# A change to a kernel

A Trainium2 kernel in raw Bass for eight cores. Each change is traced through the code before it is run; then its result is given, and at the end why.

## The inputs

From the reference program:

~~~python
kernel_name = 'mk_recurrent_d1_jaxref_r8_6a5a20'
~~~

The reference program's inputs, by name, type and shape, before any split over the cores:

~~~text
L0_attn_hidden_states: float32 [4, 1024, 256]
L0_attn_Wq: float32 [256, 2048]
L0_attn_bq: float32 [2048]
L0_attn_Wcmp: float32 [256, 1]
L0_attn_bcmp: float32 [1]
L0_attn_Wk: float32 [256, 128]
L0_attn_bk: float32 [128]
L0_attn_Wv: float32 [256, 128]
L0_attn_bv: float32 [128]
L0_attn_Wlk: float32 [256, 2048]
L0_attn_blk: float32 [2048]
L0_attn_Wlv: float32 [256, 2048]
L0_attn_blv: float32 [2048]
L0_attn_qn_w: float32 [128]
L0_attn_kn_w: float32 [128]
L0_attn_Wo: float32 [2048, 256]
L0_attn_bo: float32 [256]
L0_ffn_W1: float32 [1024, 256]
L0_ffn_W2: float32 [256, 1024]
L0_ffn_W3: float32 [1024, 256]
~~~

## The kernel

This version passes the check below. Parts that the changes do not touch are left out, as marked.

~~~python
from contextlib import ExitStack
import concourse.bass as bass
from concourse import mybir
F32, F16, BF16 = mybir.dt.float32, mybir.dt.float16, mybir.dt.bfloat16
ALU, ACT, AX = mybir.AluOpType, mybir.ActivationFunctionType, mybir.AxisListType
B, S, HID, NH, D, FF = 4, 1024, 256, 16, 128, 1024
CORES = 8
PARTS = CORES // B
P = 128
RATIO, TOPK = 4, 8
HALF = D // 4
ROT = 2 * HALF
KC = HID // P
# ... lines 14 to 25 left out
CHUNKS = tuple(-(-n // P) for n in SEEN)
MS = [sum(SEEN[i] - CUT[i] for i in range(t)) for t in range(QT + 1)]
FC = FF // P
W = 512
TILES = NH * QT
# ... lines 31 to 34 left out
LAG_EXP, LAG_SEL, LAG_SCALE, LAG_TURN, LAG_PV = 1, 2, 3, 4, 5
# ... lines 36 to 38 left out
FWHT_SCALE = float(FF) ** -0.5
# ... lines 40 to 46 left out
    return out, at
SM, SM_COLS = layout((("kw", D), ("qw", D), ("kws", ROT), ("qws", ROT), ("wcmp", HID), ("bcmp", 1), ("bk", D),
                      ("wkv", KC * 2 * D), ("bv", D), ("bo", HID), ("bvt", NH), ("qwt", 1), ("kwt", 1)))
CS, CS_COLS = layout((("ident", P), ("keep", P), ("next", P), ("group", CT), ("had", P), ("natural", C // P * C)))
BF, BF_COLS = layout((("ident", P), ("mask_l", 2 * 2 * P), ("mask_s", MS[QT])))
ET = C // P
TAB_K, TAB_E, TAB_Q = 0, KT, KT + ET
TAB = KT + ET + QT
def chain():
    out = []
    for q in range(QUADS):
        g, t = divmod(q, QT)
        if t == 0:
            out += [(KEY, g, 0, QT * q - 5), (KEY, g, 1, QT * q - 4)]
        else:
            out += [(KEY, g, t + 1, QT * q - 4)]
        out += [(QRY, g, t, QT * q - 2)]
    return out
CHAIN = chain()
UNIT = {c[0:3]: n for n, c in enumerate(CHAIN)}
AHEAD = {"project": 5, "square": 4, "rotate": 4, "sum": 3, "factor": 2, "scale": 1, "turn": 0}
VSTEP = (2, 3, 6, 10, 14)
SPLIT_HI = {(0, 0): -12, (0, 1): -11, (1, 0): -14, (1, 1): -13, (2, 0): -6, (2, 1): -5}
START, LAST = -1, TILES + LAG_PV + 1
PROJ, TURN, VAL, HAD, FFU, DOWN, WOUT = range(7)
# ... lines 72 to 80 stand in the diff
WARM = 22
def timetable():
    jobs = {m: [] for m in range(START, LAST)}
    for n, (_, _, _, ready) in enumerate(CHAIN):
        for kind, m in ((TURN, ready), (PROJ, ready - AHEAD["project"])):
            if m >= 0:
                jobs[m].append((kind, n))
    for g in range(NG):
        for j in range(KT):
            jobs[g * QT * HG + VSTEP[j]].append((VAL, g * KT + j))
    for m in jobs:
        jobs[m].sort(key=lambda j: (j[0] != TURN, j[0], j[1]))
# ... lines 93 to 104 stand in the diff
    ctx = ExitStack()
    with ctx:
        def sb(name, shape, dt):
            return ctx.enter_context(nc.sbuf_tensor(name, shape, dt))
        def bank(name):
            return ctx.enter_context(nc.psum_tensor(name, [P, W], F32))
        def sem(name):
            return ctx.enter_context(nc.semaphore(name))
        w2f = sb("w2f", [P, FC, HID], F32)
        wof = sb("wof", [P, NH, HID], F32)
        stg = [sb("stage0", [P, KC * FF], F32), sb("stage1", [P, KC * FF], F32)]
        w1f, w3f = (stg[n][:, :].rearrange("p (k f) -> p k f", k=KC) for n in range(2))
        xio = stg[0][:, 0:QT * HID].rearrange("p (t h) -> p t h", t=QT)
        f_z = stg[0][:, QT * HID:2 * QT * HID].rearrange("p (t h) -> p t h", t=QT)
        gate = stg[1][:, 0:QT * HID].rearrange("p (t h) -> p t h", t=QT)
        sums = sb("sums", [P, QT, HID], F32)
        sml = sb("sml", [P, SM_COLS], F32)
        cs = sb("cs", [P, CS_COLS], F32)
        mask_words = sb("mask_words", [P, BF_COLS // 2], F32)
        identb, mask_l, mask_s = (mask_words[:, :].bitcast(BF16)[:, a:b] for a, b in BF.values())
        mask_l = mask_l.rearrange("p (n k) -> p n k", n=2)
        ones_f = sb("ones_f", [P, P], F32)
        eps_c = sb("eps_c", [P, 3], F32)
        tabc, tabs = sb("tabc", [P, TAB, ROT], F32), sb("tabs", [P, TAB, ROT], F32)
        plain_w = sb("plain_w", [P, 1], F32)
# ... lines 130 to 152 left out
        also, _ = layout((("tables", (KT + ET + QT) * 3 * HALF), ("y", C), ("sq", C), ("t1", ET * ROT), ("t2", ET * ROT), ("r", ET),
                          ("s", ET)))
# ... lines 155 to 178 left out
        hid = sb("hid", [P, HALVES * FC, HW], F32)
        c_cv = hid[:, HALVES * FC - 1, :].rearrange(by_tile, e=ET)
        f_th = sb("f_th", [P, 2, HW], F32)
        f_a, f_g = sb("f_a", [P, HID], F32), sb("f_g", [P, HID], F32)
        def par(name, rows=slice(0, P)):
            a, b = SM[name]
            return sml[rows, a:b]
        def cst(name, rows=slice(0, P)):
            a, b = CS[name]
            return cs[rows, a:b]
        ident, keep, following = cst("ident"), cst("keep"), cst("next")
        natural = cst("natural").rearrange("p (e c) -> p e c", e=ET)
        wkv = par("wkv").rearrange("p (k d) -> p k d", k=KC)
        def over_heads(row, n=HG):
            return row.rearrange("p (o d) -> p o d", o=1).broadcast_to([P, n, row.shape[1]])
        def per_head(col, n=HG, width=D):
            return col.rearrange("p (h o) -> p h o", o=1).broadcast_to([P, n, width])
        J = [bank("proj0"), bank("proj1"), bank("proj2")]
        SC = [bank("score0"), bank("score1"), bank("score2")]
        T = bank("turn")
        X = bank("context")
        LG, WT = slice(0, RATIO * NT), slice(RATIO * NT, RATIO * NT + NT)
        late_in = sem("late_in")
        consts_in, small_in, tables_in, spread_in, masks_in = (
            sem("consts_in"), sem("small_in"), sem("tables_in"), sem("spread_in"), sem("masks_in"))
        x_in = [sem("x_in0"), sem("x_in1")]
        w_in = [sem("wq_in"), sem("wk_in"), sem("wv_in")]
        b_in = [sem("bq_in"), sem("bk_in")]
        w2_in, wo_in, xr_in, o_out = sem("w2_in"), sem("wo_in"), sem("xr_in"), sem("o_out")
        stage_in = [sem("stage_in%d" % i) for i in range(2)]
        set_done, tabk_ready, tabq_ready = sem("set_done"), sem("tabk_ready"), sem("tabq_ready")
        had_step, had_done = sem("had_step"), sem("had_done")
        plain_one, plain_done = sem("plain_one"), sem("plain_done")
        bv_done = sem("bv_done")
        ln_stats, ln_aggr, ln_log, ln_rstd, xn_rows = (
            sem("ln_stats"), sem("ln_aggr"), sem("ln_log"), sem("ln_rstd"), sem("xn_rows"))
        xt_done, xth_done, xtl_done = sem("xt_done"), sem("xth_done"), sem("xtl_done")
        xqt_done, xqh_done, xqf_done, xql_done = sem("xqt_done"), sem("xqh_done"), sem("xqf_done"), sem("xql_done")
        lg_done, lt_done, c_step, lw_sub, lw_exp, lw_done, wt_done, bd_done, ent_done, ent_copied = (
            sem("lg_done"), sem("lt_done"), sem("c_step"), sem("lw_sub"), sem("lw_exp"), sem("lw_done"),
            sem("wt_done"), sem("bd_done"), sem("ent_done"), sem("ent_copied"))
        cv_rows, cv_turned, cv_done = sem("cv_rows"), sem("cv_turned"), sem("cv_done")
        ckv_done, ck_sq, ck_log, ck_rstd, ck_step, ck_turned, ckh_done, comp_done = (
            sem("ckv_done"), sem("ck_sq"), sem("ck_log"), sem("ck_rstd"), sem("ck_step"), sem("ck_turned"),
            sem("ckh_done"), sem("comp_done"))
        w_hi = [sem("wq_hi"), sem("wk_hi"), sem("wv_hi")]
        w_lo = [sem("wq_lo"), sem("wk_lo"), sem("wv_lo")]
        proj_done, biased, squared, summed = sem("proj_done"), sem("biased"), sem("squared"), sem("summed")
        fac_log, fac_done, q_negated = sem("fac_log"), sem("fac_done"), sem("q_negated")
        rot_parts, rotated, k_scaled = sem("rot_parts"), sem("rotated"), sem("k_scaled")
        hi_done, lo_done, v_done = sem("hi_done"), sem("lo_done"), sem("v_done")
        scores_done, top8_done, locmax_done, max_done, exp_done = (
            sem("scores_done"), sem("top8_done"), sem("locmax_done"), sem("max_done"),
            sem("exp_done"))
        sum_sel, den_done, sel_done, p_ready, turned, pt_ready, pv_done, ctx_done = (
            sem("sum_sel"), sem("den_done"), sem("sel_done"), sem("p_ready"), sem("turned"), sem("pt_ready"),
            sem("pv_done"), sem("ctx_done"))
        th_done, gate_done, hid_done = sem("th_done"), sem("gate_done"), sem("hid_done")
        fth_done, y_done, s_done, z_done, base_done, tile_done = (
            sem("fth_done"), sem("y_done"), sem("s_done"), sem("z_done"), sem("base_done"), sem("tile_done"))
        psc_ready, logistic_step = sem("psc_ready"), sem("logistic_step")
        def bank_of(kind, n):
            return J[PLACE[kind, n] % len(J)]
        def sparse_cols(t):
            return SEEN[t]
        def split_tile(m):
            q, h = divmod(m, HG)
            return (q, *divmod(q, QT), h)
        def keys_before(g, j):
            return ((g - 1) * QT + min(j, QT - 1)) * HG + HG
        def k_count(g, j):
            return g * KT + j + 1
        ROWS = ((KS0, NT), (0, KS0))
        GROUPS = ((3, 4, 5, 6, 7), (0, 1, 2))
        QUERY_BANK = (SC[2], X)
        def key_rows_bank(n):
            return (T[:, 0:KC * P].rearrange("p (k r) -> p k r", k=KC), slice(0, KC), slice(W, KVR)) if n == KC else \
                (SC[n][:, :], n, slice(0, W))
        CONTEXT_AFTER = {q * HG + HG - 1: q for q in range(QUADS)}
        paced = {nc.vector.engine: sem("dve_paced"), nc.gpsimd.engine: sem("pool_paced")}
        def by_itself(eng):
            eng.sem_inc(paced[eng.engine], 1)
        block = ctx.enter_context(nc.Block())
        @block.sync
        def _(sp):
            def load_rows(n):
                a, b = ROWS[n]
                sp.dma_start(xrow[:, a:b, :],
                             x[a * P:b * P, :].rearrange("(t p) h -> p t h", p=P)).then_inc(x_in[n], 16)
            def load_weights(g, a):
                if g:
                    sp.wait_ge(w_lo[a], KC * g)
                sp.dma_start(wst[:, a, :, :].rearrange("p k d -> p (k d)"),
                             wqkv[g * P:g * P + P, a * KC * W:(a + 1) * KC * W]).then_inc(w_in[a], 16)
            def load_bias(g, a):
# ... lines 274 to 279 stand in the diff
            load_weights(0, 1)
            load_rows(1)
# ... lines 282 to 295 stand in the diff
            sp.wait_ge(ckv_done, 1)
            sp.dma_start(wof[:, :, :].rearrange("p h d -> p (h d)"), wo).then_inc(wo_in, 16)
            load_weights(1, 2)
            for g in range(1, NG):
                load_bias(g, 1)
                if g + 1 < NG:
                    load_weights(g + 1, 1)
                load_bias(g, 0)
                if g == 2:
                    sp.wait_ge(proj_done, PLACE[FFU, HALVES * FC - 1] + 1)
                    sp.dma_start(stg[0][:, :], w2t).then_inc(w2_in, 16)
                if g + 1 < NG:
                    load_weights(g + 1, 0)
                    load_weights(g + 1, 2)
            sp.wait_ge(had_step, 6)
            sp.dma_start(xio[:, :, :], xown.rearrange("(t p) h -> p t h", p=P)).then_inc(xr_in, 16)
            for t in range(QT):
                sp.wait_ge(tile_done, t + 1)
                sp.dma_start(out[t * P:t * P + P, :], xio[:, t, :]).then_inc(o_out, 16)
            sp.wait_ge(o_out, 16 * QT)
        @block.gpsimd
        def _(pool):
            def weights_low(g, a, k):
                pool.wait_ge(w_hi[a], g * KC + k + 1)
                pool.tensor_tensor(wcl[:, g % 2, a, k, :], wst[:, a, k, :], wch[:, g % 2, a, k, :],
                                   ALU.subtract).then_inc(w_lo[a], 1)
            def rotate(n):
# ... lines 323 to 330 left out
                pool.tensor_tensor(rot1[:, :, :], of[:, :, 0:ROT], over_heads(tabc[:, tab, :]),
                                   ALU.mult).then_inc(rot_parts, 1)
                halves = of[:, :, 0:ROT].rearrange("p h (a d) -> p h a d", a=2)
                turned_tab = tabs[:, tab:tab + 1, :].rearrange("p o (a d) -> p o a d", a=2)
                pool.tensor_tensor(rot2[:, :, :, :], halves[:, :, ::-1, :], turned_tab.broadcast_to([P, HG, 2, HALF]),
                                   ALU.mult).then_inc(rot_parts, 1)
# ... lines 337 to 340 left out
            def k_scale(n):
                pool.wait_ge(fac_done, n + 1)
                pool.wait_ge(rotated, n + 1)
                to = y[:, n % YB, :, :]
                pool.tensor_tensor(to, to, per_head(rk[:, n % FB, :]), ALU.mult).then_inc(k_scaled, 1)
            def scale(m):
# ... lines 347 to 352 left out
                pool.tensor_scalar(prob[:, h, C:W], prob[:, h, C:W], rden[:, h, 1:2], 1.0,
                                   ALU.mult, ALU.mult).then_inc(p_ready, 1)
            def base(t):
# ... lines 356 to 358 left out
                pool.tensor_tensor(sums[:, t, :], sums[:, t, :], gate[:, t, :], ALU.mult).then_inc(z_done, 1)
                pool.wait_ge(z_done, t + 1)
                pool.tensor_tensor(xio[:, t, :], xio[:, t, :], sums[:, t, :], ALU.add).then_inc(base_done, 1)
            def hadamard_stage(n, minus):
                src, dst = stg[n % 2], stg[1 - n % 2]
                r = (1 << n) * HID
                a = src[:, :].rearrange("p (g two r) -> p g two r", two=2, r=r)
# ... lines 366 to 371 left out
                    pool.tensor_tensor(o[:, :, 1, :], a[:, :, 0, :], a[:, :, 1, :], ALU.subtract).then_inc(had_step, 1)
                else:
                    pool.tensor_tensor(o[:, :, 0, :], a[:, :, 0, :], a[:, :, 1, :], ALU.add).then_inc(had_step, 1)
            def rope_tables(first, of, count, w, ws, done):
                at = slice(first, first + count)
                four = [P, count, 2, HALF]
                flat = "p t a d -> p t (a d)"
                def by_row(name):
                    return par(name)[:, 0:ROT].rearrange("p (o a d) -> p o a d", o=1, a=2).broadcast_to(four)
                cos = angles[:, of:of + count, 0:1, :].broadcast_to(four)
                pool.tensor_tensor(tabc[:, at, 0:ROT].rearrange("p t (a d) -> p t a d", a=2), cos, by_row(w),
                                   ALU.mult).then_inc(done, 1)
                pool.tensor_tensor(tabs[:, at, :].rearrange("p t (a d) -> p t a d", a=2), angles[:, of:of + count, 1:3, :],
                                   by_row(ws), ALU.mult).then_inc(done, 1)
            pool.memset(eps_c[:, 0:1], LN_EPS)
            pool.memset(eps_c[:, 1:2], RMS_EPS)
            pool.memset(eps_c[:, 2:3], RMS_EPS * D).then_inc(set_done, 1)
            pool.memset(ones_f[:, :], 1.0).then_inc(set_done, 1)
            pool.memset(plain_w[0:ROT, :], 1.0).then_inc(plain_one, 1)
            pool.memset(prob[:, :, :], 0.0).then_inc(set_done, 1)
            for k in range(KC):
                weights_low(0, 1, k)
            pool.wait_ge(tables_in, 16)
            pool.wait_ge(small_in, 16)
            rope_tables(TAB_K, 0, KT + ET, "kw", "kws", tabk_ready)
# ... lines 397 to 405 stand in the diff
            k_scale(3)
            rotate(4)
            for k in range(KC):
                weights_low(0, 2, k)
            for m in range(LAST):
                if 0 <= m - LAG_SCALE < TILES:
                    scale(m - LAG_SCALE)
                for n in units_at("scale", m):
                    if CHAIN[n][0] == KEY:
                        k_scale(n)
                for n in units_at("rotate", m):
                    rotate(n)
                for (a, k), at in SPLIT_HI.items():
                    for g in range(NG):
                        if g and m == g * QT * HG + at + 1:
                            weights_low(g, a, k)
                if m in BUTTERFLY_STEPS:
                    hadamard_stage(*divmod(BUTTERFLY_STEPS.index(m), 2))
                if m in BASE_STEPS:
                    base(BASE_STEPS.index(m))
        @block.scalar
        def _(act):
            def weights_high(g, a, k):
                act.wait_ge(w_in[a], 16 * (g + 1))
                if g >= 2:
                    last = PLACE[VAL, (g - 1) * KT - 1] if a == 2 else PLACE[PROJ, UNIT[(QRY, KEY)[a], g - 2, (QT - 1, KT - 1)[a]]]
# ... lines 432 to 439 left out
            def v_rows(n):
                act.wait_ge(proj_done, PLACE[VAL, n] + 1)
                g, j = divmod(n, KT)
# ... lines 443 to 446 left out
            def factors(n):
                kind, g, t, _ = CHAIN[n]
                act.wait_ge(summed, n + 1)
                if kind == QRY:
                    at = (g * QT + t) % QB
                    first, to = nrq[:, at, :], rq[:, at, :]
                    act.activation(first, ss[:, n % FB, :], ACT.Ln, bias=eps_c[:, 2:3]).then_inc(fac_log, 1)
                else:
                    first = to = rk[:, n % FB, :]
                    act.activation(first, ss[:, n % FB, :], ACT.Ln, bias=eps_c[:, 1:2], scale=1.0 / D).then_inc(fac_log, 1)
                act.wait_ge(fac_log, n + 1)
                act.activation(to, first, EXP, scale=-0.5).then_inc(fac_done, 1)
            def q_negate(n):
                _, g, t, _ = CHAIN[n]
                at = (g * QT + t) % QB
                act.wait_ge(fac_done, n + 1)
                act.activation(nrq[:, at, :], rq[:, at, :], ACT.Copy, scale=-1.0).then_inc(q_negated, 1)
            def high(n):
                kind, g, j, _ = CHAIN[n]
                act.wait_ge(proj_done, PLACE[TURN, n] + 1)
# ... lines 467 to 475 left out
                of = bank_of(TURN, n)[:, :].rearrange("p (h d) -> p h d", h=HG)
# ... lines 477 to 507 left out
            def hidden_gate(n):
                place = PLACE[FFU, n]
                act.wait_ge(proj_done, place + 1)
                if n >= 2:
                    act.wait_ge(gate_done, n - 1)
                logistic(f_th[:, n % 2, :], bank_of(FFU, n)[:, 0:HW], 1.0, th_done)
# ... lines 514 to 519 left out
            def turned_rows(m):
# ... lines 521 to 524 left out
                cols = (CHUNKS[split_tile(m)[2]] + 2) * P
                act.activation(pt[:, i, 0:cols], T[:, 0:cols], ACT.Copy).then_inc(pt_ready, 1)
# ... lines 527 to 532 left out
            def rows_high(n):
                of, k, cols = key_rows_bank(n)
                act.wait_ge(xt_done, n + 1)
                act.activation(xnh[:, k, cols], of, ACT.Copy).then_inc(xth_done, 1)
# ... lines 537 to 542 left out
            def block_exp():
                act.wait_ge(lw_sub, 1)
                act.activation(c_lw[:, :, :], c_lw[:, :, :], EXP).then_inc(lw_exp, 1)
# ... lines 546 to 552 left out
            def compressed_norms():
                act.wait_ge(ck_step, 2)
                act.activation(c_r[:, :], c_s[:, :], ACT.Ln, bias=eps_c[:, 1:2], scale=1.0 / D).then_inc(ck_log, 1)
                act.wait_ge(ck_log, 1)
                act.activation(c_r[:, :], c_r[:, :], EXP, scale=-0.5).then_inc(ck_rstd, 1)
            def compressed_high():
                act.wait_ge(ck_turned, 1)
                act.activation(ckh[:, :], T[:, 0:C], ACT.Copy).then_inc(ckh_done, 1)
            def compressed_values():
                act.wait_ge(cv_turned, 1)
                act.activation(cvf[:, :, :], X[:, 0:C].rearrange("p (e d) -> p e d", e=ET),
                               ACT.Copy).then_inc(cv_done, 1)
            def plain_weights():
                rows = slice(ROT, D)
                act.activation(plain_w[rows, :], par("qwt", rows), ACT.Copy, scale=par("kwt", rows)).then_inc(plain_done, 1)
            act.wait_ge(set_done, 2)
            act.preload_act_table_set(LOG_EXP)
            norm_factors(0)
            for k in range(KC):
                weights_high(0, 1, k)
            for n in range(KC + 1):
                rows_high(n)
            norm_factors(1)
            for k in range(KC):
                queries_high(k)
# ... lines 578 to 613 stand in the diff
                    scale(m - LAG_SCALE)
                if 0 <= m - LAG_EXP < TILES:
                    exps(m - LAG_EXP)
                for n in units_at("factor", m):
                    factors(n)
                for (a, k), at in SPLIT_HI.items():
                    for g in range(NG):
                        if g and m == g * QT * HG + at:
                            weights_high(g, a, k)
                for kind, n in JOBS[m]:
                    if kind == VAL:
                        v_rows(n)
                    elif kind == TURN:
                        high(n)
                    elif kind in (HAD, FFU, DOWN):
                        {HAD: hadamard_rows, FFU: hidden_gate, DOWN: output_gate}[kind](n)
                for n in units_at("square", m):
                    squares(n)
                for n in units_at("factor", m):
                    if CHAIN[n][0] == QRY:
                        q_negate(n)
                if 0 <= m - LAG_TURN < TILES:
                    turned_rows(m - LAG_TURN)
        @block.vector
        def _(dve):
            def add_bias(n):
                kind, g, j, _ = CHAIN[n]
                a = int(kind == KEY)
                dve.wait_ge(b_in[a], 16 * (g + 1))
                dve.wait_ge(proj_done, PLACE[PROJ, n] + 1)
                if n >= YB:
                    dve.wait_ge(proj_done, PLACE[TURN, n - YB] + 1)
                dve.tensor_tensor(y[:, n % YB, :, :].rearrange("p h d -> p (h d)"), bank_of(PROJ, n)[:, :],
                                  qkb_in[:, a, :], ALU.add).then_inc(biased, 1)
# ... lines 648 to 650 left out
            def low(n):
# ... lines 652 to 658 left out
                of = bank_of(TURN, n)[:, :].rearrange("p (h d) -> p h d", h=HG)
                if kind == QRY:
# ... lines 661 to 663 left out
                    dve.scalar_tensor_tensor(l, of, plain_w[:, 0:1], h, ALU.mult, ALU.subtract).then_inc(lo_done, 1)
# ... lines 665 to 691 left out
            def shift(m):
                (q, _, _, h), i = split_tile(m), m % 2
                dve.wait_ge(locmax_done, m + 1)
                dve.tensor_scalar(nm[:, i, :], st[:, i, 0:9:8], 0.1 * NEG, nrq[:, q % QB, h:h + 1], ALU.max,
                                  ALU.mult).then_inc(max_done, 1)
            def select(m):
# ... lines 698 to 700 left out
                dve.scalar_tensor_tensor(prob[:, h, 0:ns], marked[:, i, 0:ns], 0.5 * PICKED, SC[m % 3][:, 0:ns],
                                         ALU.is_ge, ALU.mult, accum_out=den[:, i, 0:1]).then_inc(sum_sel, 1)
            def guard(m):
                i = m % 2
                dve.wait_ge(sum_sel, m + 1)
                dve.tensor_scalar(den[:, i, :], den[:, i, :], DEN_MIN, 2.0, ALU.max, ALU.mult).then_inc(den_done, 1)
            def factors(m):
                dve.wait_ge(den_done, m + 1)
                dve.reciprocal(rden[:, m % HG, :], den[:, m % 2, :]).then_inc(sel_done, 1)
# ... lines 710 to 717 left out
            def normalise_rows(n):
                dve.wait_ge(ln_rstd, n + 1)
                for t in GROUPS[n]:
                    dve.tensor_scalar(xrow[:, t, :], xrow[:, t, :], lnm[:, t, 0:1], lnr[:, t:t + 1], ALU.subtract,
                                      ALU.mult).then_inc(xn_rows, 1)
            def rows_low(n):
                of, k, cols = key_rows_bank(n)
                dve.wait_ge(xth_done, n + 1)
                dve.tensor_tensor(xnl[:, k, cols], of, xnh[:, k, cols], ALU.subtract).then_inc(xtl_done, 1)
# ... lines 727 to 729 left out
            def row_logits(first, last):
                dve.wait_ge(small_in, 16)
                dve.wait_ge(xn_rows, last)
                for n in range(first, last):
# ... lines 734 to 736 left out
                    dve.tensor_tensor_reduce(c_dot[:, n % 2, :], xrow[:, t, :], par("wcmp"), 1.0, 0.0, ALU.mult, ALU.add,
# ... lines 738 to 741 left out
            def logits_less_maxima():
                dve.wait_ge(lt_done, 1)
                dve.tensor_scalar(c_lw[:, :, :].rearrange("c r t -> c (r t)"), X[0:CT, LG], par("bcmp", slice(0, CT)),
# ... lines 745 to 750 left out
            def block_weights():
# ... lines 752 to 756 left out
                dve.tensor_tensor(c_lw[:, :, :], c_lw[:, :, :], over_block(c_gr[:, :]), ALU.mult).then_inc(lw_done, 1)
            def block_diagonal():
                dve.wait_ge(wt_done, 1)
                dve.tensor_tensor(c_bd[:, :, :], X[:, WT].rearrange("p (t o) -> p t o", o=1).broadcast_to([P, NT, CT]),
                                  cst("group").rearrange("p (o c) -> p o c", o=1).broadcast_to([P, NT, CT]),
                                  ALU.mult).then_inc(bd_done, 1)
            ends = slice(KVR, TAB)
# ... lines 764 to 769 left out
                dve.tensor_tensor(c_cv[:, :, :], rows[:, :, D:2 * D], over_heads(par("bv"), ET),
                                  ALU.add).then_inc(cv_rows, 1)
            def rotate_entries():
                dve.wait_ge(ck_sq, 1)
                dve.tensor_reduce(c_s[:, :], c_sq[:, :, :], AX.X, ALU.add).then_inc(ck_step, 1)
                dve.wait_ge(tabk_ready, 2)
                dve.tensor_tensor(c_t1[:, :, :], c_y[:, :, 0:ROT], tabc[:, TAB_E:TAB_E + ET, :],
                                  ALU.mult).then_inc(ck_step, 1)
                pairs = "p e (a d) -> p e a d"
                halves = c_y[:, :, 0:ROT].rearrange(pairs, a=2)
                dve.tensor_tensor(c_t2[:, :, :].rearrange(pairs, a=2), halves[:, :, ::-1, :],
                                  tabs[:, TAB_E:TAB_E + ET, :].rearrange(pairs, a=2), ALU.mult).then_inc(ck_step, 1)
                dve.wait_ge(ck_step, 4)
                dve.tensor_tensor(c_y[:, :, 0:ROT], c_t1[:, :, :], c_t2[:, :, :], ALU.add).then_inc(ck_step, 1)
                dve.wait_ge(ck_rstd, 1)
                dve.wait_ge(ck_step, 5)
                dve.tensor_tensor(c_y[:, :, :], c_y[:, :, :], per_head(c_r[:, :], ET), ALU.mult).then_inc(ck_step, 1)
            def compressed_low():
                dve.wait_ge(ckh_done, 1)
                dve.tensor_tensor(ckl[:, :], T[:, 0:C], ckh[:, :], ALU.subtract).then_inc(comp_done, 1)
            def hidden(n):
                bank_ = bank_of(FFU, n)
                dve.wait_ge(th_done, n + 1)
                if n:
# ... lines 794 to 800 stand in the diff
                                         ALU.mult).then_inc(y_done, 1)
            def attention_sum(n):
                g, t = divmod(n, QT)
                dve.wait_ge(proj_done, PLACE[WOUT, n] + 1)
                if g:
                    dve.wait_ge(s_done, n - QT + 1)
                before = sums[:, t, :] if g else par("bo")
                dve.tensor_tensor(sums[:, t, :], bank_of(WOUT, n)[:, 0:HID], before, ALU.add).then_inc(s_done, 1)
            def last_share(t):
                n = (NG - 1) * QT + t
                dve.wait_ge(proj_done, PLACE[WOUT, n] + 1)
                dve.wait_ge(y_done, t + 1)
                dve.tensor_tensor(f_z[:, t, :], bank_of(WOUT, n)[:, 0:HID], gate[:, t, :], ALU.mult).then_inc(s_done, 1)
            def result(t):
                dve.wait_ge(s_done, (NG - 1) * QT + t + 1)
                dve.wait_ge(base_done, t + 1)
                dve.tensor_tensor(xio[:, t, :], f_z[:, t, :], xio[:, t, :], ALU.add).then_inc(tile_done, 1)
            row_statistics(0)
            normalise_rows(0)
            row_statistics(1)
            for n in range(KC + 1):
                rows_low(n)
            normalise_rows(1)
            row_logits(0, 4)
            queries_low(0)
            add_bias(0)
            queries_low(1)
            row_logits(4, 5)
# ... lines 829 to 853 stand in the diff
                if sel:
                    select(m - LAG_SEL)
                if new:
                    top8(m)
                if sel:
                    guard(m - LAG_SEL)
                if new:
                    mark(m)
                if sel:
                    factors(m - LAG_SEL)
                if new:
                    shift(m)
                if m == 0:
                    sum_squares(4)
                    add_bias(5)
                for kind, n in JOBS[m]:
                    if kind == PROJ:
                        add_bias(n)
                    elif kind == TURN:
                        low(n)
                    elif kind in (FFU, DOWN):
                        {FFU: hidden, DOWN: gating}[kind](n)
                    elif kind == WOUT:
                        if n < (NG - 1) * QT:
                            attention_sum(n)
# ... lines 879 to 886 left out
        def _(pe):
            def split_product(out_, lhs, rhs, start, stop):
                pairs = ((lhs[0], rhs[0]), (lhs[0], rhs[1]), (lhs[1], rhs[0]))
                for n, (l, r) in enumerate(pairs):
                    ins = pe.matmul(out_, l, r, start=start and n == 0, stop=stop and n == 2)
                return ins
            def project(n):
                kind, g, j, _ = CHAIN[n]
                bank_ = turn_of(PROJ, n)
                a, xh, xl = (1, xnh, xnl) if kind == KEY else (0, xqh, xql)
                if g == 0:
                    if kind == QRY:
                        pe.wait_ge(xql_done, KC)
                    else:
                        pe.wait_ge(xtl_done, KC + 1)
                pe.wait_ge(w_lo[a], KC * (g + 1))
                rows = slice(j * P, j * P + P)
                for k in range(KC):
                    ins = split_product(bank_[:, :], (xh[:, k, rows], xl[:, k, rows]),
                                        (wch[:, g % 2, a, k, :], wcl[:, g % 2, a, k, :]), k == 0, k == KC - 1)
                ins.then_inc(proj_done, 1)
            def project_values(n):
                g, j = divmod(n, KT)
                bank_ = turn_of(VAL, n)
                pe.wait_ge(w_lo[2], KC * (g + 1))
                rows = slice(j * P, j * P + P)
                for k in range(KC):
                    ins = split_product(bank_[:, :], (xnh[:, k, rows], xnl[:, k, rows]),
                                        (wch[:, g % 2, 2, k, :], wcl[:, g % 2, 2, k, :]), k == 0, k == KC - 1)
                ins.then_inc(proj_done, 1)
            def turn_heads(n):
                kind, g, j, _ = CHAIN[n]
                bank_ = turn_of(TURN, n)
                if kind == KEY:
                    pe.wait_ge(k_scaled, k_count(g, j))
                else:
                    pe.wait_ge(rotated, n + 1)
                for h in range(HG):
                    ins = pe.matmul(bank_[:, h * P:h * P + P], y[:, n % YB, h, :], ident, start=(h == 0),
                                    stop=(h == HG - 1), is_transpose=True)
                ins.then_inc(proj_done, 1)
            def scores(m):
# ... lines 929 to 938 left out
                keys = slice(t * P, t * P + 2 * P)
                split_product(to[:, C:W], qs, (kh[:, h, keys], kl[:, h, keys]), True, True).then_inc(scores_done, 1)
            def turn(m):
# ... lines 942 to 947 left out
                for n, b in enumerate(blocks):
# ... lines 949 to 951 left out
            def values(m):
# ... lines 953 to 960 left out
                jobs = [cvf[:, n, :] for n in range(CHUNKS[t])] + [vf[:, t, h, :], vf[:, t + 1, h, :]]
                for n, v in enumerate(jobs):
                    cols = slice(n * P, n * P + P)
                    ins = pe.matmul(X[:, h * P:h * P + P], v, pt[:, i, cols], start=(n == 0),
                                    stop=(n == len(jobs) - 1))
# ... lines 966 to 1011 left out
                                        start=(k == 0), stop=(k == KC - 1))
                ins.then_inc(ckv_done, 1)
            def turn_compressed():
                pe.wait_ge(ck_step, 6)
                for e in range(ET):
                    ins = pe.matmul(T[:, 0:C], c_y[:, e, :], natural[:, e, :], start=(e == 0), stop=(e == ET - 1))
                ins.then_inc(ck_turned, 1)
            def order_values():
                pe.wait_ge(cv_rows, 1)
                for to in range(ET):
                    for e in range(ET):
                        ins = pe.matmul(X[:, to * P:to * P + P], natural[:, e, to * P:to * P + P], c_cv[:, e, :],
                                        start=(e == 0), stop=(e == ET - 1))
                ins.then_inc(cv_turned, 1)
            def turn_of(kind, n):
                place = PLACE[kind, n]
                if place >= len(J):
                    before, k = ORDER[place - len(J)]
                    done = {PROJ: biased, TURN: lo_done, VAL: v_done, HAD: had_done, FFU: hid_done, DOWN: y_done,
                            WOUT: s_done}[before]
                    pe.wait_ge(done, k + 1)
                return J[place % len(J)]
            def hadamard(n):
                bank_ = turn_of(HAD, n)
                pe.wait_ge(had_step, 6)
# ... lines 1037 to 1047 stand in the diff
                for i, w in enumerate((w1f, w3f)):
                    for k in range(KC):
                        ins = pe.matmul(bank_[:, i * HW:i * HW + HW], w[:, k, hcol], xqf[:, k, rows], start=(k == 0),
                                        stop=(k == KC - 1))
                ins.then_inc(proj_done, 1)
# ... lines 1053 to 1059 stand in the diff
                ins.then_inc(proj_done, 1)
            def attention_out(q):
                bank_ = turn_of(WOUT, q)
                pe.wait_ge(ctx_done, q + 1)
                if q == 0:
                    pe.wait_ge(wo_in, 16)
                for h in range(HG):
                    ins = pe.matmul(bank_[:, 0:HID], ctx_f[:, q % 2, h, :], wof[:, q // QT * HG + h, :], start=(h == 0),
                                    stop=(h == HG - 1))
                ins.then_inc(proj_done, 1)
            def keep_warm(n, where):
                for _ in range(n):
                    pe.matmul(where[:, 0:P], ones_f[:, :], ones_f[:, :], start=True, stop=True)
            pe.wait_ge(set_done, 2)
            keep_warm(WARM, J[2])
# ... lines 1075 to 1102 stand in the diff
            project(4)
            project(5)
            for m in range(LAST):
                for kind, n in JOBS[m]:
                    {PROJ: project, TURN: turn_heads, VAL: project_values, HAD: hadamard, FFU: up, DOWN: down,
                     WOUT: attention_out}[kind](n)
                if 0 <= m - LAG_PV < TILES:
                    values(m - LAG_PV)
                if 0 <= m - LAG_TURN < TILES:
                    turn(m - LAG_TURN)
                if 0 <= m + 1 < TILES:
                    scores(m + 1)
def shape_constants(part):
    import numpy as np
    f4 = np.float32
    token = np.arange(S).reshape(NT, P)
    keys, mine = token[list(ORDER_OF[part][KS0:])].reshape(-1), token[list(QUERY_OF[part])].reshape(-1)
    inv = f4(1) / (10000.0 ** (np.arange(HALF) * (2.0 / ROT))).astype(f4)
    order = token[list(ORDER_OF[part])].reshape(-1)[RATIO - 1::RATIO]
    where = np.concatenate([keys, order, mine]).astype(f4)
    ang = (where[:, None] * inv[None, :]).astype(f4).astype(np.float64)
    cos, sin = np.cos(ang), np.sin(ang)
    tables = np.stack([cos, -sin, sin], 1).astype(f4).reshape(TAB, P, 3 * HALF).transpose(1, 0, 2).reshape(P, -1)
    tables = np.ascontiguousarray(tables)
# ... lines 1127 to 1156 left out
def kernel(**inputs):
# ... lines 1158 to 1172 left out
    shared = {
# ... lines 1174 to 1176 left out
        "w1t": rows(np.ascontiguousarray(g["L0_ffn_W1"].T)),
        "w3t": rows(np.ascontiguousarray(g["L0_ffn_W3"].T)),
# ... lines 1179 to 1181 left out
    hidden = a("hidden_states")
    maps = []
    for core in range(CORES):
        b, part = divmod(core, PARTS)
        consts, spread, tables, masks = shape_constants(part)
        by_tile = hidden[b].reshape(NT, P, HID)
# ... lines 1188 to 1196 left out
    for core in range(CORES):
        b, part = divmod(core, PARTS)
        whole[b, list(QUERY_OF[part])] = r.results[core]["out"].reshape(QT, P, HID)
    return whole.reshape(B, S, HID)
~~~

## The check

Each version is built for the chip and then run in the instruction-level simulator with its race detector on. The run must end, and the outputs must be finite and agree with the reference within bounds. A version can fail by a data race, a semaphore race, a deadlock, NaN or inf, wrong values, a read of memory that it has not written, or a refusal by the build. The simulator fills memory that was never written with NaN and refuses most reads of bytes that still belong to an earlier tile.

## Change 1, to the kernel above

~~~diff
--- before.py
+++ after.py
@@ -72,9 +72,9 @@
 HALVES = 2
 HW = OWN // HALVES
 HT = HW // P
-FILL = 5
+FILL = 7
 STEPS = {HAD: (38, 39, 40, 41), DOWN: (50, 54, 57, 60),
-         FFU: (START,) * FILL + (1, 3, 5, 7, 9, 11, 13, 15, 17, 19, 21),
+         FFU: (START,) * FILL + (5, 7, 9, 11, 13, 15, 17, 19, 21),
          WOUT: tuple(QT * q + 10 for q in range(QUADS - 1)) + (LAST - 1,)}
 BUTTERFLY_STEPS = (25, 27, 29, 31, 33, 35)
 BASE_STEPS = (56, 57, 61, 64)
@@ -93,12 +93,15 @@
     for kind, steps in STEPS.items():
         for n, m in enumerate(steps):
             jobs[m].append((kind, n))
-    jobs[START] = [(PROJ, 0), (PROJ, 1), (FFU, 0), (FFU, 1), (FFU, 2), (TURN, 0), (TURN, 1), (PROJ, 2), (FFU, 3),
-                   (FFU, 4), (TURN, 2), (PROJ, 3), (PROJ, 4), (PROJ, 5)]
+    jobs[START] = [(PROJ, 0), (PROJ, 1), (FFU, 0), (FFU, 1), (FFU, 2), (FFU, 3), (FFU, 4), (TURN, 0), (TURN, 1),
+                   (PROJ, 2), (FFU, 5), (PROJ, 3), (FFU, 6), (TURN, 2), (PROJ, 4), (PROJ, 5)]
     return jobs
 JOBS = timetable()
 ORDER = [j for m in sorted(JOBS) for j in JOBS[m]]
 PLACE = {j: n for n, j in enumerate(ORDER)}
+def up_of(n):
+    side, r = divmod(n, HALVES * FC // 2)
+    return r // (FC // 2), side * (FC // 2) + r % (FC // 2)
 def units_at(task, m):
     return [n for n, c in enumerate(CHAIN) if c[3] - AHEAD[task] == m]
 def program(nc, x, xown, wqkv, qkb, wo, w1t, w3t, w2t, small, consts, spread, tables, masks, out):
@@ -274,6 +277,11 @@
                 if g:
                     sp.wait_ge(biased, UNIT[(QRY, KEY)[a], g - 1, (QT - 1, KT - 1)[a]] + 1)
                 sp.dma_start(qkb_in[:, a, :], qkb[g * P:g * P + P, a * W:a * W + W]).then_inc(b_in[a], 16)
+            def load_up(side):
+                cols = slice(side * FF // 2, (side + 1) * FF // 2)
+                for n, src in enumerate((w1t, w3t)):
+                    sp.dma_start((w1f, w3f)[n][:, :, cols],
+                                 src.rearrange("p (k f) -> p k f", k=KC)[:, :, cols]).then_inc(stage_in[n], 16)
             late, had = SM["wkv"][0], CS["had"][0]
             load_rows(0)
             sp.dma_start(cs[:, 0:had], consts[:, 0:had]).then_inc(consts_in, 16)
@@ -282,14 +290,14 @@
             sp.dma_start(sml[:, 0:late], small[:, 0:late]).then_inc(small_in, 16)
             load_bias(0, 1)
             sp.dma_start(scrap("tables"), tables).then_inc(tables_in, 16)
-            for n, src in enumerate((w1t, w3t)):
-                sp.dma_start(stg[n][:, :], src).then_inc(stage_in[n], 16)
+            load_up(0)
+            load_weights(0, 0)
             sp.dma_start(c_spread, spread).then_inc(spread_in, 16)
-            load_weights(0, 0)
             load_bias(0, 0)
             sp.dma_start(sml[:, late:SM_COLS], small[:, late:SM_COLS]).then_inc(late_in, 16)
             sp.dma_start(cs[:, had:CS_COLS], consts[:, had:CS_COLS]).then_inc(late_in, 16)
             sp.dma_start(mask_words[:, :], masks).then_inc(masks_in, 16)
+            load_up(1)
             load_weights(0, 2)
             load_weights(1, 1)
             load_weights(1, 0)
@@ -397,9 +405,9 @@
             rotate(0)
             rotate(1)
             k_scale(0)
-            k_scale(1)
             for k in range(KC):
                 weights_low(0, 0, k)
+            k_scale(1)
             rope_tables(TAB_Q, TAB_Q, QT, "qw", "qws", tabq_ready)
             rotate(2)
             rotate(3)
@@ -578,36 +586,38 @@
                 queries_full(k)
             squares(0)
             squares(1)
+            hidden_gate(0)
             factors(0)
-            block_exp()
             for k in range(KC):
                 weights_high(0, 0, k)
-            hidden_gate(0)
+            hidden_gate(1)
             factors(1)
-            hidden_gate(1)
+            block_exp()
             hidden_gate(2)
             act.wait_ge(late_in, 32)
             act.activation(bvh[:, :], par("bvt"), ACT.Copy, scale=0.5).then_inc(bv_done, 1)
             plain_weights()
+            hidden_gate(3)
+            hidden_gate(4)
             copy_entries()
             high(0)
             high(1)
             squares(2)
             compressed_squares()
-            hidden_gate(3)
             compressed_norms()
-            factors(2)
-            q_negate(2)
-            hidden_gate(4)
+            hidden_gate(5)
             compressed_high()
-            compressed_values()
             act.wait_ge(plain_one, 1)
             act.wait_ge(plain_done, 1)
             high(2)
+            compressed_values()
             squares(3)
+            factors(2)
+            q_negate(2)
+            hidden_gate(6)
+            factors(3)
             for k in range(KC):
                 weights_high(0, 2, k)
-            factors(3)
             squares(4)
             for m in range(LAST):
                 if 0 <= m - LAG_SCALE < TILES:
@@ -794,7 +804,8 @@
                     dve.wait_ge(hid_done, n)
                 dve.tensor_tensor(f_a[:, :], f_th[:, n % 2, :], bank_[:, 0:HW], ALU.mult).then_inc(gate_done, 1)
                 dve.wait_ge(gate_done, n + 1)
-                dve.tensor_tensor(hid[:, n, :], f_a[:, :], bank_[:, HW:2 * HW], ALU.mult).then_inc(hid_done, 1)
+                half, j = up_of(n)
+                dve.tensor_tensor(hid[:, half * FC + j, :], f_a[:, :], bank_[:, HW:2 * HW], ALU.mult).then_inc(hid_done, 1)
             def gating(t):
                 dve.wait_ge(fth_done, t + 1)
                 dve.scalar_tensor_tensor(gate[:, t, :], bank_of(DOWN, t)[:, 0:HID], FWHT_SCALE, f_g[:, :], ALU.mult,
@@ -829,25 +840,27 @@
             add_bias(1)
             row_logits(5, NT)
             sum_squares(0)
+            hidden(0)
             logits_less_maxima()
             sum_squares(1)
             block_weights()
-            hidden(0)
+            hidden(1)
             block_diagonal()
-            hidden(1)
             hidden(2)
+            hidden(3)
+            hidden(4)
             low(0)
             low(1)
             add_bias(2)
             compressed_rows()
-            hidden(3)
             rotate_entries()
+            hidden(5)
+            add_bias(3)
             sum_squares(2)
-            hidden(4)
             compressed_low()
             low(2)
-            add_bias(3)
             sum_squares(3)
+            hidden(6)
             add_bias(4)
             for m in range(LAST):
                 sel, new = 0 <= m - LAG_SEL < TILES, 0 <= m < TILES
@@ -1037,11 +1050,11 @@
                 pe.matmul(bank_[:, :], cst("had"), stg[1][:, n * W:n * W + W], start=True,
                           stop=True).then_inc(proj_done, 1)
             def up(n):
-                half, j = divmod(n, FC)
+                half, j = up_of(n)
                 bank_ = turn_of(FFU, n)
-                if n == 0:
+                if j % (FC // 2) == 0 and half == 0:
                     for staged in stage_in:
-                        pe.wait_ge(staged, 16)
+                        pe.wait_ge(staged, 16 * (j // (FC // 2) + 1))
                     pe.wait_ge(xqf_done, KC)
                 hcol = slice(j * P, j * P + P)
                 rows = slice(half * HW, half * HW + HW)
@@ -1053,7 +1066,7 @@
             def down(t):
                 bank_ = turn_of(DOWN, t)
                 rows = slice(t % HT * P, t % HT * P + P)
-                pe.wait_ge(hid_done, (t // HT + 1) * FC)
+                pe.wait_ge(hid_done, HALVES * FC)
                 pe.wait_ge(had_done, KC * FF // W)
                 for j in range(FC):
                     ins = pe.matmul(bank_[:, 0:HID], hid[:, t // HT * FC + j, rows], w2f[:, j, :], start=(j == 0), stop=(j == FC - 1))
@@ -1075,28 +1088,28 @@
             pe.wait_ge(consts_in, 16)
             key_rows()
             query_rows()
-            keep_warm(6, J[2])
             pe.wait_ge(set_done, 3)
             project(0)
             project(1)
-            keep_warm(8, J[2])
             up(0)
+            up(1)
             turn_logits()
-            up(1)
+            up(2)
+            up(3)
             weights_by_row()
-            up(2)
+            up(4)
             entries(range(0, NT // 2))
             entries(range(NT // 2, NT))
             turn_heads(0)
             turn_heads(1)
             project(2)
             compressed_rows()
-            up(3)
-            up(4)
+            up(5)
+            project(3)
+            up(6)
             turn_compressed()
+            turn_heads(2)
             order_values()
-            turn_heads(2)
-            project(3)
             pe.wait_ge(comp_done, 1)
             pe.wait_ge(masks_in, 16)
             scores(0)
~~~

### Trace

1. The diff, in order.
 - `FILL` 5 to 7, with FFU steps now 5..21.
 - `jobs[START]` gets a new order over the J banks, and `up_of` is new.
 - `load_up(side)` sends half-column DMAs into `w1f`/`w3f`, incrementing `stage_in[n]`. It replaces one whole DMA per tensor, and the SP issue order changes.
 - Pool: `k_scale(1)` moves behind `weights_low(0, 0, k)`.
 - Activation: prologue reordered, with `hidden_gate(5)` and `(6)` added.
 - Vector: `hid` slot becomes `half * FC + j`; prologue reordered.
 - PE: `up` uses `up_of` and waits `16 * (j // (FC // 2) + 1)`; `down` waits for `HALVES * FC`; two `keep_warm` calls go; prologue reordered.

2. Counts. FC = 1024/128 = 8 and HALVES = 2, so 16 FFU units are needed. FILL gives 7 and the steps 5,7,...,21 give 9, total 16. `up_of`: n=0 gives (half 0, j 0), n=4 gives (1,0), n=7 gives (1,3), n=8 gives (0,4), n=15 gives (1,7). Each pair appears once. Slots `half*8+j` are 0-3, 8-11, 4-7, 12-15. `down` reads all j of its half and waits for 16, so every slot is written. This mapping closes.

3. Does PE order match `ORDER`? PE: project 0, 1, up 0, 1, 2, 3, 4, turn 0, 1, project 2, up 5, project 3, up 6, turn 2, project 4, 5. `jobs[START]` lists the same sequence, at places 0 to 15. `proj_done` values therefore name the right producers.

4. Can the bank waits form a cycle?
 - Place 3 (up 1) waits `biased` 1, place 4 (up 2) `biased` 2, place 5 (up 3) `hid_done` 1, place 6 (up 4) `hid_done` 2.
 - Vector runs `hidden(0)` before `logits_less_maxima`, whose turned logits follow up 1 on PE. `hidden(1)` precedes `block_diagonal`, whose producer on PE follows up 3, which needs only `hid_done` 1. Up 4 gets `hid_done` 2 from `hidden(1)`.
 - `block_weights` needs `lw_exp`. `block_exp` sits behind `hidden_gate(1)` and `factors(1)`, which need up 1 and `sum_squares(1)`, both earlier.
 - Places 7, 8, 9 wait for `hid_done` 3, 4, 5, and `hidden(2..4)` precede `low(0)`. `hidden_gate(4)` needs `gate_done` 3 and up 4, and neither waits for the entries on PE.
 No cycle so far.

5. Second half of the prologue.
 - Place 10 (up 5) waits `lo_done` 1, place 11 (project 3) `lo_done` 2, place 12 (up 6) `biased` 3. On Vector these come before `compressed_rows` and `rotate_entries`.
 - `rotate_entries` needs `ck_rstd`. Activation gives it before `hidden_gate(5)`, after `compressed_squares`, whose rows PE makes before up 5.
 - Place 13 (turn 2) waits `hid_done` 6, from `hidden(5)`, ahead of `compressed_low`. `compressed_high` waits `ck_turned`, issued on PE before turn 2. Then come `high(2)` and `low(2)`.
 - `compressed_values` waits `cv_turned`, which PE issues after turn 2; `high(2)` is ahead of it on Activation.
 - `factors(3)` needs `sum_squares(3)`, and `hidden(6)` needs `hidden_gate(6)`, which needs only `gate_done` 5. Place 15 waits `hid_done` 7.
 The printed lines show no deadlock. The insides of `copy_entries` and `entries` are left out.

6. Pool: `k_scale(1)` is now behind `weights_low(0, 0, k)`, which needs `w_hi[0]`. Activation gives that right after `factors(0)`, needing only `w_in[0]`. `turn_heads(1)` waits `k_scaled` 2, reached without any later PE work. Closed.

7. Memory. `c_cv` lies on slot 15 of `hid`. Slot 15 is written at n=15, m=21, long after `order_values`. Whether other scratch overlays slots 8 to 10 is left out. Removing the `keep_warm` calls drops only writes to J[2] whose values nobody reads; up 0 starts fresh with `start=(k == 0)` for its half-bank columns.

8. The staged loads. Before, each `stage_in[n]` received one DMA of 16, and PE waited 16. Now SP runs `load_up(0)`: `w1t` columns 0-511 raise `stage_in[0]` by 16, `w3t` raises `stage_in[1]`. It then issues `load_weights(0, 0)`; g is 0, so `if g: sp.wait_ge(...)` is skipped. Next come `c_spread`, `load_bias(0, 0)` (g = 0, no wait), two `late_in` DMAs and `mask_words`, all without a wait. Then `load_up(1)` raises the same two semaphores again.

9. Is anything holding `load_up(1)` until `load_up(0)` has landed? All SP lines between them are printed in the diff's context, and none waits. The wait for `w_lo` comes only later, in `load_weights(1, 1)`. So both DMAs on `stage_in[0]` can be in flight, total 32.

10. What does PE wait for? Up 0 has j=0, half=0: `pe.wait_ge(staged, 16 * (0 // 4 + 1))` = 16. Up 8 has j=4: 32. The second is the full total and is sound. The first can be met by a mix: say 10 engines of the first DMA and 6 of the second. The Trainium skill's DMA page states this case: an intermediate count with two DMAs in flight on one semaphore does not prove that the earlier has landed, and queue order does not order completion.

11. Does distance on the queue close it? The seven intervening transfers make it unlikely in time, but same-queue issue gives no completion order. Elsewhere the kernel avoids the pattern: `load_weights` for g ≥ 1 waits for `w_lo[a]`, which follows the previous landing; `load_bias` waits for `biased`; `late_in` is waited at 32, its full sum; the two `load_rows` have separate semaphores. `stage_in` at 16 is the only printed wait for a part of an unordered total.

12. Weighing. Mapping, bank order and engine order close on the printed lines. The remaining fault is the wait for 16 on `stage_in[0]` and `stage_in[1]`, which increments of either half can meet. It depends on no schedule for its detection, since the missing ordering is structural. The forecast is a semaphore race reported at `up(0)`; the data read behind it is exposed only as a consequence.

Verdict before the run: it fails with a semaphore race (chance of passing: 12 in 100).

### Result

The version failed with a semaphore race.

~~~text
SemaphoreRace: PE (I-3622) waits for semaphore $117 stage_in0 >= 16, which can be met by SP (I-59) (incremented it to 16) and also by SP (I-67) (incremented it to 32): on hardware the wait may pass after either.
~~~

## Trying a fix

Steps 9 to 12 found this. The message ties it to stage_in0: SP I-59 is `load_up(0)`, SP I-67 `load_up(1)`, and the waiter is PE in `up(0)`. Each half needs its own completion count; stage_in1 has the same slip. Separate semaphores add no wait on SP.

~~~diff
--- before.py
+++ after.py
@@ -209,5 +209,5 @@
         b_in = [sem("bq_in"), sem("bk_in")]
         w2_in, wo_in, xr_in, o_out = sem("w2_in"), sem("wo_in"), sem("xr_in"), sem("o_out")
-        stage_in = [sem("stage_in%d" % i) for i in range(2)]
+        stage_in = [sem("stage_in%d" % i) for i in range(4)]
         set_done, tabk_ready, tabq_ready = sem("set_done"), sem("tabk_ready"), sem("tabq_ready")
         had_step, had_done = sem("had_step"), sem("had_done")
@@ -282,5 +282,5 @@
                 for n, src in enumerate((w1t, w3t)):
                     sp.dma_start((w1f, w3f)[n][:, :, cols],
-                                 src.rearrange("p (k f) -> p k f", k=KC)[:, :, cols]).then_inc(stage_in[n], 16)
+                                 src.rearrange("p (k f) -> p k f", k=KC)[:, :, cols]).then_inc(stage_in[2 * side + n], 16)
             late, had = SM["wkv"][0], CS["had"][0]
             load_rows(0)
@@ -1054,6 +1054,7 @@
                 bank_ = turn_of(FFU, n)
                 if j % (FC // 2) == 0 and half == 0:
-                    for staged in stage_in:
-                        pe.wait_ge(staged, 16 * (j // (FC // 2) + 1))
+                    side = j // (FC // 2)
+                    for staged in stage_in[2 * side:2 * side + 2]:
+                        pe.wait_ge(staged, 16)
                     pe.wait_ge(xqf_done, KC)
                 hcol = slice(j * P, j * P + P)
~~~

Each of the four semaphores now receives one DMA of 16, and `up(0)` and `up(8)` wait for the full 16 on the two of their side, so no other increment can meet either wait. Two more semaphores are allocated; the printed ones number little over a hundred, so the limit should hold. The larger risk is a fault hidden so far: scratch in left-out lines that shares `hid` slots 8 to 10, or a wait in the reordered prologue. Chance of passing: 80 in 100.

The patched version passed the check.

The run confirms that the race on `stage_in` is gone and that the reordered prologue passes in the simulator; the patched version was not run on a chip. The patch cures the fault: each half has its own pair of semaphores, each raised by one DMA and waited for in full. It gives up two semaphores and no overlap. The forecast's risk over `hid` slots 8 to 10 rested on left-out lines, and the run did not bear it out.

## Why change 1 failed

The deciding rule is in the Trainium skill's DMA page: completion on one issuing queue is not first-in first-out, and two DMAs in flight on one semaphore can fill a partial count before the earlier has landed. In the original kernel each `stage_in[n]` had one DMA, and the later load of `stg[0]` used `w2_in`. By that page a chip could also read stale `w1f` or `w3f` columns in `up(0)`.

The trace in hindsight. The forecast was right. Steps 8 to 10 decided it.

The seven intervening transfers of step 11 hold for each semaphore. Between the two loads on `stage_in[0]` stand the first w3t half, weights, spread, bias, two on `late_in` and masks; `stage_in[1]` also has seven, with the second w1t half in place of the first w3t half.

Step 5 says `hidden_gate(6)` "needs only `gate_done` 5". It also waits for `proj_done` at place 12 + 1 = 13; `up(6)` supplies it, so the conclusion stands.

The pass of the patched version settles the deadlock doubts of steps 4 to 6 and the overlay of slots 8 to 10 that step 7 left open, for the simulator only. That version keeps the new orders and mapping.

To carry over. When two DMAs raise the same semaphore, as the halves of a split load may, check whether any wait for less than the full total can run while both are in flight; position on the issuing queue does not order their completion.
